# A change to a kernel

A Trainium2 kernel in raw Bass. Each change is traced through the code before it is run; then its result is given, and at the end why.

## The inputs

From the reference program:

~~~python
kernel_name = 'mk_decoder_postln_d1_seqx_r8_e1b203'
~~~

The reference program's inputs, by name, type and shape:

~~~text
x: float32 [1, 1024, 128]
ctx_1024: float32 [1, 6404, 128]
mask_SxS2_ik0: int32 [1024, 6404]
L0_attn_Wq: float32 [128, 128]
L0_attn_bq: float32 [128]
L0_attn_Wk: float32 [128, 8]
L0_attn_bk: float32 [8]
L0_attn_Wv: float32 [128, 8]
L0_attn_bv: float32 [8]
L0_attn_Wo: float32 [128, 128]
L0_attn_bo: float32 [128]
L0_xattn_Wq: float32 [128, 128]
L0_xattn_bq: float32 [128]
L0_xattn_Wk: float32 [128, 128]
L0_xattn_bk: float32 [128]
L0_xattn_Wv: float32 [128, 128]
L0_xattn_bv: float32 [128]
L0_xattn_Wo: float32 [128, 128]
L0_xattn_bo: float32 [128]
L0_ffn_router_w: float32 [8, 128]
L0_ffn_router_b: float32 [8]
L0_ffn_expert_w: float32 [8, 128, 128]
L0_ffn_expert_b: float32 [8, 128]
~~~

## The kernel

This version passes the check below. Parts that the changes do not touch are left out, as marked.

~~~python
from contextlib import ExitStack
import concourse.bass as bass
from concourse import mybir
F32 = mybir.dt.float32
F32R = mybir.dt.float32r
BF16 = mybir.dt.bfloat16
I32 = mybir.dt.int32
U32 = mybir.dt.uint32
U8 = mybir.dt.uint8
ALU = mybir.AluOpType
ACT = mybir.ActivationFunctionType
AX = mybir.AxisListType
ds = bass.ds
P = 128
D = 128
Q = 1024
QT = Q // P
HALF = Q // 2
# ... lines 19 to 21 left out
KS, KC = 1024, 256
SBLK, CBLK = KS // P, KC // P
NBLK = SBLK + CBLK
# ... lines 25 to 37 left out
UNITS = 16
SELF_U = 8
# ... lines 40 to 49 left out
SELF = UNITS * SELF_U
STEPS = SELF + UNITS * NBLK
ROWS = STEPS
KV = 108
def X(j, b):
    return SELF + NBLK * j + b
def place(s):
    return (s - SELF) // NBLK, (s - SELF) % NBLK
# ... lines 58 to 67 stand in the diff
        k = counts.get(kind, 0)
        at[key] = (kind, k, p % banks, order[p - banks][0] if p >= banks else None)
        counts[kind] = k + 1
    return at
def row_kind(r):
    return "mrow" if r >= SELF and (r - SELF) % RU >= SRU else "rt"
def col_kind(s):
    return "mcol" if s >= SELF and (s - SELF) % NBLK >= SBLK else "st"
rt_order = [(("row", r), "rt") for r in range(LEAD)]
st_order = []
for s_ in range(STEPS + 1):
# ... lines 79 to 81 left out
    st_order += [(n_, "mv" if n_ == "vm" else "st") for n_ in ST_JOBS.get(s_, ())]
    if s_ < STEPS:
        st_order += [((s_, f_), col_kind(s_)) for f_ in range(2)]
RT_AT, ST_AT = ring(rt_order, 2), ring(st_order, 3)
FREED = {"rt": ("rt_free", 0), "mrow": ("mrow_free", 1), "mk": ("mk_done", 1),
         "st": ("st_free", 0), "mcol": ("mexp", 1), "mv": ("mv_done", 1)}
PV = {s_: s_ + 1 if s_ < SELF else SELF + SBLK * place(s_)[0] + place(s_)[1] + 1
      for s_ in range(STEPS) if col_kind(s_) == "st"}
# ... lines 90 to 99 stand in the diff
    with ctx:
        def sb(name, shape, dt=F32):
            return ctx.enter_context(nc.sbuf_tensor(name, shape, dt))
        def ps(name, shape):
# ... lines 104 to 108 left out
        x = sb("x", [P, QT, D])
        xT = sb("xT", [P, Q])
        wq_s, wo_s = sb("wq_s", [P, D]), sb("wo_s", [P, D])
        wq_x, wk_x, wv_x, wo_x = (sb(n, [P, D]) for n in ("wq_x", "wk_x", "wv_x", "wo_x"))
        wk_s, wv_s = sb("wk_s", [P, DH]), sb("wv_s", [P, DH])
        bqrow, bkrow = sb("bqrow", [1, D]), sb("bkrow", [1, DH])
# ... lines 115 to 118 left out
        bk_x = sb("bk_x", [P, 1])
# ... lines 120 to 143 left out
        ctxn, ctxm = sb("ctxn", [P, KS]), sb("ctxm", [P, KC])
        mxs = sb("mxs", [P, 2, 2, QT])
        mxc = sb("mxc", [P, 2, 2 + NP, QT])
        finx = sb("finx", [P, QT])
# ... lines 148 to 150 left out
        aTr, aT = sb("aTr", [P, HALF]), sb("aT", [P, HALF])
        den, rden = sb("den", [64, P]), sb("rden", [64, P])
        xq_full, xq_low, xq_high = sb("xq_full", [P, HALF]), sb("xq_low", [P, HALF]), sb("xq_high", [P, HALF], F32R)
        wcol = sb("wcol", [P, 63], BF16)
        fl = sb("fl", [P, 2])
        sm = sb("sm", [P, 28])
        down = sb("down", [P, NP])
        steer = sb("steer", [1, 2], I32)
# ... lines 159 to 165 stand in the diff
        br = sb("br", [P, E])
        be = sb("be", [E, D])
        m0 = 2 * HALFT
        big = sb("big", [P, m0 + 3 * HALFT // 4 + KPAD // 2], I32)
# ... lines 170 to 179 left out
        we = big[:, s1_:s1_ + E * D].bitcast(F32).rearrange("p (e o) -> p e o", e=E)
# ... lines 181 to 185 left out
        def experts_room(first):
            room = big[:, first:first + 7 * HALF].bitcast(F32)
            return (room[:, 0:4 * HALF].rearrange("p (t e) -> p t e", e=4 * D),
                    room[:, 4 * HALF:6 * HALF].rearrange("p (t e) -> p t e", e=2 * D),
                    room[:, 6 * HALF:7 * HALF].rearrange("p (t e) -> p t e", e=D))
        e_prod, e_two, e_sum = zip(experts_room(0), experts_room(s2_))
        vroom = Vx[:, :, :, :].rearrange("p b h w -> p (b h w)")
        qfull, qlow, qhigh = vroom[:, 0:Q], vroom[:, Q:2 * Q], vroom[:, 2 * Q:3 * Q].bitcast(F32R)
        q0z = [vroom[:, (6 + h) * HALF:(7 + h) * HALF] for h in range(DIRECT)]
        q0hi = [vroom[:, (8 + h) * HALF:(9 + h) * HALF].bitcast(F32R) for h in range(DIRECT)]
        kz, khi = vroom[:, 5 * Q:6 * Q], vroom[:, 6 * Q:7 * Q].bitcast(F32R)
        coefT = prob[0:E, 1, :]
        be_rows = [prob[:, 3 + h, 0:HALF].rearrange("p (t d) -> p t d", d=D) for h in range(2)]
        outs = prob[:, 2, :].rearrange("p (t d) -> p t d", d=D)
        qd = {a: dram(f"qd_{a}", [2, DH, HEADS, Q]) for a in "sx"}
        kd, pd = dram("kd", [HEADS, PROD, KPAD]), dram("pd", [1, KUSE])
        od = {a: dram(f"od_{a}", [UNITS, 4, 32, 256]) for a in "sx"}
        RT = [ps(f"RT{n}", [P, Q]) for n in range(2)]
        ST = [ps(f"ST{n}", [P, 512]) for n in range(3)]
# ... lines 205 to 216 stand in the diff
        def S(name):
            return sems[name]
        block = ctx.enter_context(nc.Block())
# ... lines 220 to 222 left out
        def q_part(a, f, b, j0, j1):
            r, ph = PRODUCTS[f] + 2 * b * DH, j0 // 8
            return (Qs[r:r + 2 * DH, j0:j1, :].bitcast(F32),
                    qd[a].rearrange("p d (u f) q -> (p d) u f q", f=2)
                    [:, j0 - 8 * ph:j1 - 8 * ph, f, ph * HALF:(ph + 1) * HALF])
        def tokens(ph):
            return slice(ph * HALF, (ph + 1) * HALF)
# ... lines 230 to 233 left out
        def wait_count(eng, semaphore, value):
            eng.wait_ge(semaphore, value)
            eng.sem_inc(S("passed"), 1)
# ... lines 237 to 246 left out
        def _(sp):
            def load(dst, src, name):
                sp.dma_start(dst, src).then_inc(S(name), 16)
# ... lines 250 to 270 left out
            def o_rows(G):
                sp.wait_ge(S("o_copied"), G + 1)
                load(od["sx"[G // UNITS]][G % UNITS].rearrange("q r k -> (q r) k"), osb[:, G % 2, :], f"o_in{G % 2}")
            def o_back(a, ph, units):
# ... lines 275 to 277 left out
                if k > 1:
                    before = ("s0", "s1", "x0")[k - 2]
                    sp.wait_ge(S("rt_free"), number(RT_AT, before + " spread"))
# ... lines 281 to 291 left out
            def store_x_queries(ph):
                for k in range(2):
                    sp.wait_ge(S(("xq_high", "xq_low")[k]), ph + 1)
                    load(qd["x"][k].rearrange("d h q -> h d q")[:, :, tokens(ph)],
                         (xq_high[:, :].bitcast(F32), xq_low[:, :])[k], "xq_out")
            def gather_x_queries(ph, parts=range(4)):
# ... lines 298 to 302 left out
                sp.wait_ge(S("xq_out"), 32 * (ph + 1))
                if ph:
                    sp.wait_ge(S("xq_in"), 80 * ph)
# ... lines 306 to 308 left out
            def more_keys():
                sp.wait_ge(S("steered"), 1)
                n1 = sp.snap(sp.value_load(steer[0:1, 0:1], min_val=1, max_val=NP))
                with sp.Fori(0, n1) as i:
                    wait_count(sp, S("mk_done"), sp.snap(i + 2))
                    for b in range(4):
                        sp.dma_start(kd[:, b * DH:(b + 1) * DH, ds(sp.snap(i * KC + KS), KC)],
                                     (kx_hi[:, KS:KUSE].bitcast(F32), kx_lo[:, KS:KUSE])[b // 2]) \
                            .then_inc(S("kd_more"), 16)
            for h in range(2):
# ... lines 319 to 322 left out
                if h == 0:
                    sp.wait_ge(S("q_out"), 32)
# ... lines 325 to 327 left out
            for h in range(UNITS):
# ... lines 329 to 332 left out
                if h in (1, 2):
                    if h == 1:
                        sp.wait_ge(S("q_out"), 64)
# ... lines 336 to 354 left out
                if h == 4:
                    load(ctxn[:, :], t["ctxT"][:, KPAD - KS:KPAD], "ctx_in")
                if h in (6, 7, 8):
                    if h == 6:
                        sp.wait_ge(S("rt_free"), number(RT_AT, "k"))
                    for b in ((0,), (1, 2), (3,))[h - 6]:
                        load(kd[:, b * DH:(b + 1) * DH, 0:KS],
                             (khi.bitcast(F32), kz)[b // 2], "kd_out")
                if h == 9:
                    o_back("s", 0, 8)
                if h == 12:
                    store_x_queries(0)
                    gather_x_queries(0)
                if h == 13:
                    sp.wait_ge(S("pen_made"), 1)
# ... lines 370 to 381 stand in the diff
                if j in (0, 8):
                    o_rows(UNITS + j - 1)
                    o_back(*(("s", 1, 8) if j == 0 else ("x", 0, 8)))
# ... lines 385 to 394 left out
                if j == UNITS - 1:
                    o_back("x", 1, 6)
            def direct_rows(G, q1):
                sp.wait_ge(S("o_copied"), G + 1)
# ... lines 399 to 408 left out
            sp.wait_ge(S("stored"), 16 * QT)
        @block.gpsimd
        def _(pool):
# ... lines 412 to 449 left out
            def normalise(a, ph):
                k, w = NORMS[a, ph], tiles(ph)
                pool.wait_ge(S("var"), 4 * k)
                step(g_.tensor_scalar(rstd[:, w], mv[:, w, 1], EPS, None, ALU.add))
                g_.tensor_tensor(rstd[:, w], rstd[:, w], mhalf[:, :], ALU.pow).then_inc(S("std"), 1)
                pool.wait_ge(S("std"), k)
                for q in range(4 * ph, 4 * ph + 4):
                    g_.tensor_scalar(x[:, q, :], x[:, q, :], mv[:, q, 0:1], rstd[:, q:q + 1],
                                     ALU.subtract, ALU.mult).then_inc(S("xn"), 1)
            def split_max(G):
                pool.wait_ge(S("mx"), G + 1)
                if G:
                    pool.wait_ge(S("mx_turned"), G)
                parts = finx[:, :].rearrange("p (f t) -> p f t", f=2)
                g_.tensor_copy(mxh[:, :, 0, :], parts).then_inc(S("mx_part"), 1)
                pool.wait_ge(S("mx_part"), G + 1)
                g_.tensor_tensor(mxh[:, :, 1, :], parts, mxh[:, :, 0, :].bitcast(F32), ALU.subtract) \
                    .then_inc(S("mx_split"), 1)
            def low_x_queries(ph):
                pool.wait_ge(S("st_free"), number(ST_AT, f"s{ph} q"))
                if ph:
                    pool.wait_ge(S("xq_out"), 32 * ph)
                g_.tensor_tensor(xq_low[:, :], xq_full[:, :], xq_high[:, :].bitcast(F32), ALU.subtract) \
                    .then_inc(S("xq_low"), 1)
# ... lines 474 to 477 left out
            def next_bias(ph):
                pool.wait_ge(S("st_ready"), number(ST_AT, f"s{ph} turn"))
                add_bias(bo_sum[:, :], tiles(ph))
            pool.wait_ge(S("s_k_ready"), 1)
            for m in range(2):
                load_mask(m)
            pool.wait_ge(S("s_k_z"), 2)
            pool.wait_ge(S("s_k_hi"), 2)
            pool.wait_ge(S("s_k_stack"), 1)
# ... lines 487 to 496 left out
            for m in range(2 * QT):
                q, w = m // 2, m % 2
                if m in MAX_AHEAD:
                    split_max(MAX_AHEAD[m])
# ... lines 501 to 506 left out
                if m in MAX_BETWEEN:
                    split_max(MAX_BETWEEN[m])
                if q:
                    pool.wait_ge(S("mask_used"), m + 1)
                    g_.tensor_tensor(sums.bitcast(I32), sums.bitcast(I32), dead8.bitcast(I32), ALU.add) \
# ... lines 512 to 517 stand in the diff
                    pool.wait_ge(S("parts_known"), 1)
                    g_.tensor_copy((Kr, Kc)[m - 3][:, :], rowk[:, 2:3].to_broadcast([P, KUSE])).then_inc(S("k_clean"), 1)
                if m == 5:
                    for f in range(2):
                        g_.tensor_copy(sel[:, :, f, :, :], ident[0:64, 0:64].rearrange("p (u f j) -> p j f u", f=2, j=4)
                                       [:, :, f, :].unsqueeze(3).to_broadcast([64, 4, 8, DH])).then_inc(S("sel_made"), 1)
                if m == 6:
                    pool.wait_ge(S("in_bo"), 48)
                    add_bias(bo["s"][:, :], slice(0, QT))
                if m == 7:
                    pool.wait_ge(S("in_w"), 16 * 15)
                    g_.tensor_copy(bv_wide[:, :], bv_x[:, :].to_broadcast([P, P])).then_inc(S("bias_tile"), 1)
                if m == 13:
                    pool.wait_ge(S("q_out"), 64)
                    pool.wait_ge(S("kd_out"), 64)
                    g_.tensor_copy(Vx[:, :, :, DH:VW], real[:, :].unsqueeze(2).unsqueeze(3).to_broadcast([P, NB, HEADS, 1])) \
# ... lines 534 to 540 stand in the diff
            split_max(12)
            low_x_queries(0)
            pool.wait_ge(S("st_free"), number(ST_AT, "bias"))
            step(g_.tensor_tensor(bo_sum[:, :], bo_sum[:, :], bo["x"][:, :], ALU.add))
            next_bias(0)
            split_max(13)
            pool.wait_ge(S("steered"), 1)
            g_.tensor_scalar(penr, cdead, sc1[:, 0:1], None, ALU.mult).then_inc(S("pen_made"), 1)
# ... lines 549 to 561 left out
            def usual():
                def load_rows(U, part):
                    w = (slice(0, 512), slice(512, KS), slice(KS, KUSE))[part]
                    if U and part < 2:
                        pool.wait_ge(S("rt_ready"), number(RT_AT, ("row", SELF + RU * (U - 1) + (3, 7)[part])))
                    elif U:
                        pool.wait_ge(S("mrow_ready"), number(RT_AT, ("row", SELF + RU * (U - 1) + 9)))
# ... lines 569 to 571 left out
                def load_cols(j, half):
                    w = slice(half * KUSE // 2, (half + 1) * KUSE // 2)
                    if j and half == 0:
                        pool.wait_ge(S("st_ready"), number(ST_AT, (X(j - 1, 4), 1)))
                    elif j:
                        pool.wait_ge(S("mcol"), number(ST_AT, (X(j - 1, 9), 1)))
# ... lines 578 to 586 left out
                    g_.tensor_copy(vst[:, w, :, :], Vx[:, w, h:h + 2, :]).then_inc(S(f"vs{half}"), 1)
                pool.dma_start(ctxm[:, :], t["ctxT"][:, (NP - 1) * KC:NP * KC]).then_inc(S("mctx"), 16)
                load_rows(0, 0)
                load_rows(0, 1)
# ... lines 591 to 600 stand in the diff
                    load_rows(1, part)
                split_max(UNITS)
                load_rows(2, 0)
                for j in range(UNITS):
# ... lines 605 to 610 left out
                    if j + 1 < UNITS:
                        load_cols(j + 1, 0)
                        split_max(UNITS + j + 1)
# ... lines 614 to 679 left out
            pool.wait_ge(S("st_free"), number(ST_AT, "v1"))
# ... lines 681 to 688 left out
            def upper_experts(ph, q0, q1):
                pool.wait_ge(S("st_free"), number(ST_AT, f"u{4 * ph + q1 - 1}"))
                w = slice(q0, q1)
                add(e_two[ph][:, w, :], e_prod[ph][:, w, 0:2 * D], e_prod[ph][:, w, 2 * D:4 * D])
                add(e_sum[ph][:, w, :], e_two[ph][:, w, 0:D], e_two[ph][:, w, D:2 * D])
            pool.wait_ge(S("o_copied"), 2 * UNITS)
            for q in range(2, 4):
                pool.dma_start(aTr[P - DH - 64 * (1 - q // 2):P - 64 * (1 - q // 2), (q % 2) * 256:(q % 2 + 1) * 256],
                               osb[32 * q:32 * q + DH, 1, :]).then_inc(S("o_last"), 16)
            upper_experts(0, 0, 2)
            pool.wait_ge(S("st_free"), number(ST_AT, "b0"))
            pool.wait_ge(S("f_sum"), 4 * 4)
            add(x[:, 0:4, :], x[:, 0:4, :], be_rows[0])
            upper_experts(0, 2, 4)
            pool.wait_ge(S("xn"), 16)
            g_.tensor_tensor(x[:, 0:4, :], x[:, 0:4, :], e_sum[0][:, :, :], ALU.add).then_inc(S("bias_in"), 1)
            pool.wait_ge(S("f_var"), 4)
            step(g_.tensor_scalar(rstd[:, 0:4], mv[:, 0:4, 1], EPS, None, ALU.add))
            step(g_.tensor_tensor(rstd[:, 0:4], rstd[:, 0:4], mhalf[:, :], ALU.pow))
            for q in range(4):
                g_.tensor_scalar(outs[:, q, :], x[:, q, :], mv[:, q, 0:1], rstd[:, q:q + 1], ALU.subtract, ALU.mult) \
# ... lines 710 to 719 stand in the diff
            marked = [0]
            def mark(ins):
                marked[0] += 1
                ins.then_inc(S("dve_chain"), 1)
            def settle():
                dve.wait_ge(S("dve_chain"), marked[0])
            def ch(ins):
                mark(ins)
                settle()
            v.memset(wrow[:, :], 1.0).then_inc(S("warm"), 1)
            v.memset(orow[:, :], 1.0)
            mark(v.memset(Vs[:, :, :], 1.0))
# ... lines 732 to 738 left out
            v.tensor_copy(bkr[:, :, :], bkrow[:, :].unsqueeze(1).to_broadcast([1, 9, DH])) \
                .then_inc(S("w0_ready"), 1)
# ... lines 741 to 753 left out
            dve.sem_inc(S("parts_known"), 1)
# ... lines 755 to 764 left out
            dve.sem_inc(S("bias_moved"), 1)
            dve.wait_ge(S("s_k_ready"), 1)
            v.tensor_scalar(kz[:, 0:HALF], ST[1][:, :], rowk[:, 1:2], kcon[:, 0:1], ALU.mult, ALU.add) \
                .then_inc(S("s_k_z"), 1)
            dve.wait_ge(S("q0_hi"), 1)
            dve.wait_ge(S("q0_z"), 1)
            v.scalar_tensor_tensor(out=Qs[:, 0, :], in0=q0hi[0].bitcast(F32), scalar=rowk[:, 7:8], in1=q0z[0],
                                   op0=ALU.mult, op1=ALU.add).then_inc(S("q0_stack"), 1)
            dve.wait_ge(S("s_k_z"), 1)
            dve.wait_ge(S("s_k_hi"), 1)
            v.scalar_tensor_tensor(out=Kself[:, 0:HALF], in0=khi[:, 0:HALF].bitcast(F32), scalar=rowk[:, 6:7],
                                   in1=kz[:, 0:HALF], op0=ALU.mult, op1=ALU.add).then_inc(S("s_k_stack"), 1)
            dve.wait_ge(S("in_r"), 48)
            v.tensor_scalar(bq["s"][:, :], bq["s"][:, :], SCALE, None, ALU.mult).then_inc(S("bias_moved"), 1)
            def ready(key):
                dve.wait_ge(S("rt_ready"), number(RT_AT, key))
                return RT[RT_AT[key][2]]
            def freed(ins):
                ins.then_inc(S("rt_free"), 1)
# ... lines 784 to 787 left out
            def self_max(r):
# ... lines 789 to 793 left out
                if r == SELF_U:
                    dve.wait_ge(S("s_v_ready"), 1)
                    settle()
                    v.tensor_tensor(Vs[:, :, 0:DH], ST[2][:, 0:QT * DH].rearrange("p (b d) -> p b d", d=DH),
                                    bv_s[:, :].unsqueeze(1).to_broadcast([P, QT, DH]), ALU.add) \
                        .then_inc(S("vs_made"), 1)
                if u == SELF_U - 1:
                    dve.wait_ge(S("rt_free"), number(RT_AT, ("row", r)))
                    whole_max(h, mxs[:, h % 2, :, :])
            def max_of(bank, o, u):
                o = o.rearrange("p (f t) -> p f t", f=2)
                src = bank[:, :].rearrange("p (f k) -> p f k", f=2)
# ... lines 806 to 809 left out
            def cross_max(r):
# ... lines 811 to 813 left out
                if u < SRU:
                    freed(max_of(ready(("row", r)), mxc[:, U % 2, u // 4, :], u))
# ... lines 816 to 819 left out
                with dve.Fori(0, n1) as i:
                    for k in range(2):
                        wait_count(dve, S("mrow_ready"), dve.snap(done + i * 2 + (k + 1)))
                        max_of(RT[RT_AT["row", r + k][2]], mxc[:, U % 2, ds(dve.snap(i + 2), 1), :]
                               .rearrange("p o f -> p (o f)"), SRU + k).then_inc(S("mrow_free"), 1)
                dve.wait_ge(S("rt_free"), number(RT_AT, ("row", r - 1)))
                wait_count(dve, S("mrow_free"), dve.snap(n1 * (2 * U + 2) + 1))
                whole_max(UNITS + U, mxc[:, U % 2, :, :])
# ... lines 828 to 834 stand in the diff
                w = slice(KS, KUSE)
                src = RT[RT_AT["km"][2]][:, 0:KC]
                with dve.Fori(0, n1) as i:
                    wait_count(dve, S("mk_ready"), dve.snap(i + 1))
                    wait_count(dve, S("kd_more"), dve.snap(i * 64 + 1))
                    v.tensor_scalar(kx_hi[:, w], src, bk_x[:, 0:1], None, ALU.add).then_inc(S("mk_hi"), 1)
                    wait_count(dve, S("mk_hi"), dve.snap(i + 1))
                    v.scalar_tensor_tensor(out=kx_lo[:, w], in0=src, scalar=bk_x[:, 0:1], in1=kx_hi[:, w].bitcast(F32),
                                           op0=ALU.add, op1=ALU.subtract).then_inc(S("mk_done"), 1)
            def count_flags():
                M = ready("count")
                mark(v.tensor_scalar(cdead, M[:, 0:KC], 0.0, None, ALU.is_equal))
                mark(v.tensor_reduce(fl[:, 0:1], M[:, 0:KC], AX.X, ALU.max))
                dve.wait_ge(S("dve_chain"), marked[0] - 1)
                freed(v.scalar_tensor_tensor(out=cpart, in0=M[:, 0:KC], scalar=float(Q), in1=cdead,
                                             op0=ALU.is_equal, op1=ALU.add))
                dve.wait_ge(S("rt_free"), number(RT_AT, "count"))
# ... lines 852 to 856 left out
            def steering():
# ... lines 858 to 866 left out
                dve.wait_ge(S("rt_free"), number(RT_AT, "flags"))
# ... lines 868 to 876 left out
                dve.sem_inc(S("steered"), 1)
            def sums_back(k):
                dve.wait_ge(S("den_in"), (16, 32, 48, 96)[k - 1])
                v.reciprocal(rden[:, :], den[:, :]).then_inc(S("rden"), 1)
            def spread_rows(a, ph):
                dve.wait_ge(S("o_back"), (64, 128, 192, 352)[NORMS[a, ph] - 1])
                if (a, ph) == ("x", 1):
                    dve.wait_ge(S("o_last"), 32)
                freed(v.tensor_tensor(aT[:, :], aTr[:, :], ready(f"{a}{ph} spread")[:, 0:HALF], ALU.mult))
            def statistics(ph, name):
                for q in range(4 * ph, 4 * ph + 4):
                    mark(v.bn_stats(stat[:, q, :], x[:, q, :]))
                for q in range(4 * ph, 4 * ph + 4):
                    dve.wait_ge(S("dve_chain"), marked[0] - 3 + q - 4 * ph)
                    v.bn_aggr(mv[:, q, :], stat[:, q, :]).then_inc(S(name), 1)
            def residual(a, ph):
# ... lines 893 to 896 left out
                dve.wait_ge(S("rt_free"), number(RT_AT, f"{a}{ph} y"))
                statistics(ph, "var")
            def normalised(o, ph, name):
                for q in range(4 * ph, 4 * ph + 4):
                    v.tensor_scalar(o[:, q, :], x[:, q, :], mv[:, q, 0:1], rstd[:, q:q + 1],
                                    ALU.subtract, ALU.mult).then_inc(S(name), 1)
            def bc(a):
                return a.unsqueeze(2).to_broadcast([P, 4, E])
            def router_max(ph):
# ... lines 906 to 908 left out
                dve.wait_ge(S("rt_free"), number(RT_AT, f"x{ph} logits"))
# ... lines 910 to 916 left out
            def router_weights(ph):
# ... lines 918 to 921 left out
                v.tensor_tensor(lg[:, 5, w], lg[:, 4, w], bc(rsm[:, 3, w]), ALU.mult).then_inc(S("coef"), 1)
                dve.wait_ge(S("coef"), ph + 1)
            def lower_experts(k):
                bank = ready(f"e{k}")
                for e in range(4):
                    for r in range(2):
                        q = 2 * k + r
                        if e:
                            dve.wait_ge(S("f_sum"), 8 * k + 2 * e + r - 1)
                        v.scalar_tensor_tensor(
                            out=x[:, q, :], in0=bank[:, r * 512 + e * D:r * 512 + (e + 1) * D],
                            scalar=lg[:, 5, q, e:e + 1], in1=x[:, q, :],
                            op0=ALU.mult, op1=ALU.add).then_inc(S("f_sum"), 1)
                dve.wait_ge(S("f_sum"), 8 * k + 8)
                dve.sem_inc(S("rt_free"), 1)
            def last_upper_experts():
                bank = ready("u7")
                for e in range(4):
                    if e:
                        dve.wait_ge(S("f_sum"), 32 + e)
                    v.scalar_tensor_tensor(
# ... lines 943 to 948 stand in the diff
                if s == KV:
                    dve.wait_ge(S("steered"), 1)
                    n1 = dve.snap(dve.value_load(steer[0:1, 0:1], min_val=1, max_val=NP))
                    dve.sem_inc(S("mrow_free"), 1)
                    dve.sem_inc(S("kd_more"), 1)
                    more_keys()
                if r < SELF:
# ... lines 956 to 958 left out
                if s == 70:
                    dve.wait_ge(S("in_w"), 16 * 15)
                    mark(v.memset(downx[:, :], 0.0))
                    settle()
                    mark(v.tensor_copy(downx[:, 0:NP], down[:, :]))
                    v.tensor_scalar(bq["x"][:, :], bq["x"][:, :], SCALE, None, ALU.mult).then_inc(S("bias_moved"), 1)
# ... lines 965 to 996 left out
                    lower_experts(1)
            sums_back(4)
            spread_rows("x", 1)
# ... lines 1000 to 1006 stand in the diff
            router_weights(1)
# ... lines 1008 to 1027 stand in the diff
            ch(v.reciprocal(rstd[:, 4:8], rstd[:, 4:8]))
            normalised(outs, 1, "out_done")
        @block.scalar
        def _(act):
            def first_query(h):
                act.wait_ge(S("q0_ready"), h + 1)
                src = (ST[0], O)[h]
                nc.scalar.activation(q0hi[h], src[:, :], ACT.Identity, bias=qrep[:, h:h + 1], scale=SCALE) \
                    .then_inc(S("q0_hi"), 1)
                nc.scalar.activation(q0z[h], src[:, :], ACT.Identity, bias=qcon[:, h:h + 1], scale=rowk[:, 8:9]) \
                    .then_inc(S("q0_z"), 1)
            def ready(key):
                act.wait_ge(S("st_ready"), number(ST_AT, key))
                return ST[ST_AT[key][2]]
            def freed(ins):
                ins.then_inc(S("st_free"), 1)
# ... lines 1044 to 1049 left out
            def copy_o(G):
                act.wait_ge(S("pv"), SELF_U * (G + 1))
# ... lines 1052 to 1055 left out
                nc.scalar.copy(osb[:, G % 2, :], O[:, 0:256]).then_inc(S("o_copied"), 1)
            def turned_x(a, ph):
                bank = ready(f"{a}{ph} turn")
                if a == "s" and ph == 0:
                    act.wait_ge(S("s_v_ready"), 1)
                freed(nc.scalar.copy(xT[:, tokens(ph)], bank[:, :]))
            def x_queries(ph):
                bank = ready(f"s{ph} q")
                act.wait_ge(S("bias_moved"), 3)
                if ph:
                    act.wait_ge(S("xq_out"), 32 * ph)
                nc.scalar.activation(xq_high[:, :], bank[:, :], ACT.Identity, bias=bq["x"][:, 0:1], scale=SCALE) \
                    .then_inc(S("xq_high"), 1)
                freed(nc.scalar.activation(xq_full[:, :], bank[:, :], ACT.Identity, bias=bq["x"][:, 0:1], scale=SCALE))
# ... lines 1070 to 1076 stand in the diff
                bank = ST[ST_AT["vm"][2]]
                with act.Fori(0, n1) as i:
                    wait_count(act, S("mv_ready"), act.snap(i + 1))
                    nc.scalar.copy(Vx[:, ds(act.snap(i * CBLK + SBLK), CBLK), :, 0:DH],
                                   bank[:, 0:CBLK * D].rearrange("p (b h d) -> p b h d", h=HEADS, d=DH)) \
# ... lines 1082 to 1110 left out
            nc.scalar.copy(Qs[:, 8:UNITS, :].rearrange("p h q -> p (h q)"),
                           zerof[:, 0:1].to_broadcast([P, 8 * HALF])).then_inc(S("q_clean"), 1)
            act.wait_ge(S("bias_moved"), 1)
            first_query(0)
            for h in range(2):
                act.wait_ge(S("s_k_ready"), h + 1)
                act.wait_ge(S("s_k_z"), 1)
                nc.scalar.activation(khi[:, tokens(h)], ST[1 + h][:, :], ACT.Identity, bias=krep[:, 0:1]) \
                    .then_inc(S("s_k_hi"), 1)
            nc.scalar.activation(kz[:, HALF:Q], ST[2][:, :], ACT.Identity, bias=kcon[:, 0:1], scale=rowk[:, 1:2]) \
                .then_inc(S("s_k_z"), 1)
            first_query(1)
            act.wait_ge(S("bias_moved"), 2)
            for h in range(2):
                act.wait_ge(S("q_ready"), h + 1)
                nc.scalar.activation(qhigh[:, tokens(h)], ST[h][:, :], ACT.Identity, bias=bq["s"][:, 0:1], scale=SCALE) \
                    .then_inc(S("q_high"), 1)
                nc.scalar.activation(qfull[:, tokens(h)], ST[h][:, :], ACT.Identity, bias=bq["s"][:, 0:1], scale=SCALE) \
                    .then_inc(S("q_full"), 1)
            max_copy(0, 2)
            n1 = None
# ... lines 1132 to 1145 stand in the diff
                    more_values()
                if s == X(2, 3):
                    turned_x("s", 1)
                if s == X(2, 6):
                    x_queries(1)
                if s == X(10, 3):
                    turned_x("x", 0)
# ... lines 1153 to 1155 left out
                if s in TURN:
                    max_copy(TURN[s])
# ... lines 1158 to 1173 left out
            def std(ph, ready_name, count, name):
                act.wait_ge(S(ready_name), count)
                act.wait_ge(S("cst"), 6)
                nc.scalar.activation(rstd[:, tiles(ph)], mv[:, tiles(ph), 1], ACT.Sqrt, bias=eps[:, 0:1]) \
                    .then_inc(S(name), 1)
            def biases(ph):
                freed(nc.scalar.copy(coefT[:, tokens(ph)], ready(f"c{ph}")[0:E, :]))
            def biases_out(ph):
                freed(nc.scalar.copy(be_rows[ph], ready(f"b{ph}")[:, :].rearrange("p (t d) -> p t d", d=D)))
            biases(0)
            upper_part(0)
            upper_part(1)
            biases_out(0)
            act.preload_act_table(ACT.Sqrt)
# ... lines 1188 to 1201 stand in the diff
            for q in (5, 7):
                act.wait_ge(S("out_done"), q % 4 + 1)
                act.dma_start(out.rearrange("(t p) d -> p t d", p=P)[:, q, :], outs[:, q, :]).then_inc(S("stored"), 16)
        @block.tensor
        def _(pe):
            mmul = nc.tensor.matmul
            pe.sem_inc(S("mexp"), 1)
            pe.sem_inc(S("mpv"), CBLK)
            pe.sem_inc(S("mkv"), 1)
            pe.sem_inc(S("mk_done"), 1)
            pe.sem_inc(S("mv_done"), 1)
# ... lines 1213 to 1218 left out
            def rt_place(key, chunks=False):
                kind, k, bank, prior = RT_AT[key]
                if prior is not None and not (chunks and RT_AT[prior][0] != "rt"):
                    free(*RT_AT[prior][0:2])
                return RT[bank]
            def st_place(key, chunks=False):
                kind, k, bank, prior = ST_AT[key]
                if prior is not None and not (chunks and ST_AT[prior][0] != "st"):
                    free(*ST_AT[prior][0:2])
                return ST[bank]
            def rt_done(ins):
                ins.then_inc(S("rt_ready"), 1)
            def st_done(ins):
                ins.then_inc(S("st_ready"), 1)
# ... lines 1233 to 1243 left out
            def project_values_s(b0, b1):
                if b0 == 0:
                    pe.wait_ge(S("in_r"), 48)
                    pe.wait_ge(S("s_k_stack"), 2)
                for b in range(b0, b1):
                    mm = mmul(ST[2][:, b * DH:(b + 1) * DH], xT[:, b * P:(b + 1) * P], wv_s[:, :], start=True, stop=True)
                if b1 == QT:
                    mm.then_inc(S("s_v_ready"), 1)
# ... lines 1252 to 1269 left out
            def add_values(v, slot, G=None):
                if G:
                    pe.wait_ge(S("o_copied"), G)
# ... lines 1273 to 1276 left out
            def self_row(r, f):
                h, u = r // SELF_U, r % SELF_U
                c2, q = u // 4, u % 4
                if f:
                    if u == 0:
                        have_queries(h)
                    if r == 0:
                        pe.wait_ge(S("s_k_stack"), 1)
                    if r == 4:
                        pe.wait_ge(S("s_k_stack"), 2)
# ... lines 1287 to 1300 left out
            def self_values(c):
                g, b = c // SELF_U, c % SELF_U
                if c == 0:
                    pe.wait_ge(S("vs_made"), 1)
                pe.wait_ge(S("st_free"), number(ST_AT, (c, 1)))
# ... lines 1306 to 1329 left out
            def last_keys():
                pe.wait_ge(S("in_w"), 16 * 15)
                pe.wait_ge(S("ctx_in"), 16)
                rt_done(keys_into(rt_place("k"), ctxn, KS))
            def last_values(k):
                st_done(values_into(st_place(f"v{k}"), ctxn, 4 * k, 4 * k + 4))
            def bias_product():
                o = st_place("bias")
                pe.wait_ge(S("bias_tile"), 1)
                pe.wait_ge(S("in_w"), 16 * 15)
                st_done(mmul(o[:, 0:D], bv_wide[:, :], wo_x[:, :], start=True, stop=True))
            def spread(a, ph):
                o = rt_place(f"{a}{ph} spread")
                pe.wait_ge(S("sel_made"), 2)
                pe.wait_ge(S("rden"), NORMS[a, ph])
# ... lines 1345 to 1348 left out
            def project_out(a, ph, w):
                o = rt_place(f"{a}{ph} y")
                pe.wait_ge(S("rt_free"), number(RT_AT, f"{a}{ph} spread"))
# ... lines 1352 to 1354 left out
            def turn_x(a, ph):
                o = st_place(f"{a}{ph} turn")
                pe.wait_ge(S("xn"), 4 * NORMS[a, ph])
# ... lines 1358 to 1360 left out
            def have_turned(a, ph):
                pe.wait_ge(S("st_free"), number(ST_AT, f"{a}{ph} turn"))
# ... lines 1363 to 1366 left out
            def logits(ph):
# ... lines 1368 to 1373 left out
            def lower_experts(k):
# ... lines 1375 to 1379 left out
                rt_done(mm)
            def upper_experts(q):
                o = rt_place("u7") if q == 7 else st_place(f"u{q}")
                pe.wait_ge(S("we_in"), 16)
                mm = mmul(o[:, 0:4 * D], xT[:, q * P:(q + 1) * P], we[:, 4:8, :].rearrange("p e o -> p (e o)"),
                          start=True, stop=True)
                (rt_done if q == 7 else st_done)(mm)
            def turned_weights(ph):
                o = st_place(f"c{ph}")
                pe.wait_ge(S("coef"), ph + 1)
                for q in range(4):
# ... lines 1391 to 1402 stand in the diff
            pe.wait_ge(S("w0_ready"), 1)
            for f in range(2):
                r = slice(64 * f, 64 * f + 64)
# ... lines 1406 to 1412 left out
            for h in range(2):
# ... lines 1414 to 1416 left out
                mm.then_inc(S("s_k_ready"), 1)
            pe.wait_ge(S("bias_moved"), 1)
            project_q0(1)
            for r in range(LEAD):
                if r == SELF_U:
                    pe.wait_ge(S("q0_z"), 2)
                if r == SELF_U + 2:
                    pe.wait_ge(S("vs_made"), 1)
# ... lines 1425 to 1431 left out
                elif r < SELF_U:
                    project_values_s(2 * r - SELF_U, 2 * r - SELF_U + 2)
                else:
                    warm_up(O, 2)
            for s in range(KV):
                if s == 66:
                    bias_product()
                if s == 86:
# ... lines 1440 to 1447 stand in the diff
                self_col(s, 0)
                self_row(s + LEAD, 0)
                self_col(s, 1)
                if s == 42:
                    last_keys()
                if s == 76:
                    spread("s", 0)
# ... lines 1455 to 1460 left out
                if s in TURN:
                    pe.wait_ge(S("mx_copied"), TURN[s] + 1)
# ... lines 1463 to 1488 left out
            def cross(gen):
# ... lines 1490 to 1496 left out
                def row(r, f):
                    U, u = (r - SELF) // RU, (r - SELF) % RU
                    if f:
                        if u == 0 and U % 8 == 0:
                            pe.wait_ge(S("xq_in"), 80 * (U // 8 + 1))
# ... lines 1502 to 1508 left out
                    if not f:
                        mm.then_inc(S("rt_ready" if u < SRU else "mrow_ready"), 1)
# ... lines 1511 to 1513 left out
                def more_rows(U, before):
                    with pe.Fori(0, n1) as i:
                        have_rows(pe.snap(n * U + i + 2))
                        done = pe.snap(n1 * U + i)
                        pe.wait_ge(S("rt_free"), before)
# ... lines 1519 to 1546 left out
                def more_cols(j, before):
                    with pe.Fori(0, n1) as i:
                        have_cols(pe.snap(n * j + i + 2))
                        done = pe.snap((n1 * j + i) * (2 * CBLK))
                        pe.wait_ge(S("st_free"), before)
                        pe.wait_ge(S("mexp"), pe.snap(done + 1))
                        for k in range(2 * CBLK):
# ... lines 1554 to 1556 left out
                            col_product(ST[ST_AT[s, k % 2][2]], j, SBLK + k // 2, k % 2, True).then_inc(S("mcol"), 1)
# ... lines 1558 to 1563 left out
                def chunks():
                    if not gen:
                        pe.wait_ge(S("mctx"), 16)
                        values_into(st_place("vm"), ctxm, 0, CBLK).then_inc(S("mv_ready"), 1)
                        keys_into(rt_place("km"), ctxm, KC).then_inc(S("mk_ready"), 1)
                        return
                    with pe.Fori(0, n1) as i:
# ... lines 1571 to 1573 left out
                        pe.wait_ge(S("rt_free"), number(RT_AT, ("row", KV + LEAD - 1)))
                        pe.wait_ge(S("st_free"), number(ST_AT, (KV - 1, 1)))
                        values_into(ST[ST_AT["vm"][2]], ctxm, 0, CBLK).then_inc(S("mv_ready"), 1)
                        keys_into(RT[RT_AT["km"][2]], ctxm, KC).then_inc(S("mk_ready"), 1)
# ... lines 1578 to 1580 left out
                for s in range(KV, STEPS):
# ... lines 1582 to 1616 left out
                    if s in TURN:
                        pe.wait_ge(S("mx_copied"), TURN[s] + 1)
# ... lines 1619 to 1626 left out
            def finish():
                turned_weights(0)
                upper_experts(0)
                upper_experts(1)
                expert_biases(0)
                spread("x", 1)
                upper_experts(2)
                project_out("x", 1, wo_x)
                upper_experts(3)
                warm_up(st_place("x1 turn"), 12)
                turn_x("x", 1)
                logits(1)
                lower_experts(2)
                upper_experts(4)
# ... lines 1641 to 1649 stand in the diff
            with pe.Else():
                cross(True)
                finish()
def kernel(**inputs):
# ... lines 1654 to 1680 left out
~~~

## The check

Each version is built for the chip and then run in the instruction-level simulator with its race detector on. The run must end, and the outputs must be finite and agree with the reference within bounds. A version can fail by a data race, a semaphore race, a deadlock, NaN or inf, wrong values, a read of memory that it has not written, or a refusal by the build. The simulator fills memory that was never written with NaN and refuses most reads of bytes that still belong to an earlier tile.

## Change 1, to the kernel above

~~~diff
--- before.py
+++ after.py
@@ -58,10 +58,10 @@
 RT_JOBS = {42: ("k",), 76: ("s0 spread",), 79: ("s0 y",), 94: ("count",), 99: ("flags",), KV - 1: ("km",),
            X(1, 3): ("s1 spread",), X(1, 5): ("s1 y",), X(9, 3): ("x0 spread",), X(9, 5): ("x0 y",),
            X(10, 6): ("x0 logits",), X(14, 6): ("e0",), X(15, 1): ("e1",),
-           STEPS: ("x1 spread", "x1 y", "x1 logits", "e2", "e3", "u7")}
-ST_JOBS = {66: ("bias",), 86: ("s0 turn",), 88: ("s0 q",), 90: ("v0",), 92: ("v1",), KV: ("vm",),
+           STEPS: ("x1 spread", "x1 y", "x1 logits", "e2", "e3", "u7", "b1")}
+ST_JOBS = {44: ("v0",), 46: ("v1",), 66: ("bias",), 86: ("s0 turn",), 88: ("s0 q",), KV: ("vm",),
            X(2, 3): ("s1 turn",), X(2, 6): ("s1 q",), X(10, 3): ("x0 turn",),
-           STEPS: ("c0", "u0", "u1", "b0", "u2", "u3", "x1 turn", "u4", "c1", "u5", "b1", "u6")}
+           STEPS: ("c0", "u0", "u1", "b0", "u2", "u3", "x1 turn", "u4", "c1", "u5", "u6")}
 def ring(order, banks):
     at, counts = {}, {}
     for p, (key, kind) in enumerate(order):
@@ -90,10 +90,11 @@
 def number(at, key):
     kind, k, bank, prior = at[key]
     return k + 1
-TURN = {**{SELF_U * g - 5: g for g in range(1, UNITS)}, SELF - 3: UNITS,
+TURN = {**{SELF_U * g - 6: g for g in range(1, UNITS)}, SELF - 3: UNITS,
         **{X(j, 7): UNITS + 1 + j for j in range(UNITS - 1)}}
-MAX_AHEAD = {0: 0, 2: 2, 6: 5, 9: 7, 14: 10}
-MAX_BETWEEN = {0: 1, 3: 3, 4: 4, 7: 6, 10: 8, 12: 9}
+MAX_AHEAD = {0: 0, 2: 2, 6: 5, 9: 7}
+MAX_BETWEEN = {0: 1, 3: 3, 4: 4, 7: 6, 10: 8, 15: 11}
+MAX_BEHIND = {11: 9, 13: 10}
 NORMS = {("s", 0): 1, ("s", 1): 2, ("x", 0): 3, ("x", 1): 4}
 def decoder_layer(nc, t, out):
     ctx = ExitStack()
@@ -159,7 +160,7 @@
         sc1 = sb("sc1", [P, 8])
         stat = sb("stat", [P, QT, 6])
         mv = sb("mv", [P, QT, 2])
-        rstd = sb("rstd", [P, QT])
+        rstd, shift = sb("rstd", [P, QT]), sb("shift", [P, 4])
         lg = sb("lg", [P, 6, QT, E])
         rsm = sb("rsm", [P, 4, QT])
         wr = sb("wr", [P, E])
@@ -205,12 +206,12 @@
         O = ps("O", [P, 512])
         sems = {n_: sem(n_) for n_ in (
             "in_xT in_w0 in_r in_w in_bo pool_step cst q_clean pen_rows bias_ready bias_moved parts_known "
-            "w0_ready warm sel_made s_k_ready s_k_hi s_k_z s_k_stack s_v_ready vs_made "
+            "w0_ready warm sel_made k_hi s_k_ready s_k_hi s_k_z s_k_stack s_v_ready vs_made "
             "q0_ready q0_hi q0_z q0_stack q_ready q_full q_high q_low q_out q_in0 q_in "
             "mask_in0 mask_in1 mask_used mask_added mask_counts flags steered pen_made pen_out pen_in "
             "ctx_in kd_out kd_more k_clean vx_ones kr0 kr1 kr2 kc0 kc1 vs0 vs1 mx_init x_bias bias_tile dve_chain "
             "rt_ready rt_free st_ready st_free pv mx mx_part mx_split mx_turned mx_copied max_in0 max_in1 "
-            "o_copied o_in0 o_in1 o_back o_last den_in rden var std xn xq_high xq_low xq_out xq_in "
+            "o_copied o_in0 o_in1 o_back o_last den_in rden var std std1 xn xq_high xq_low xq_out xq_in "
             "mkv mctx mk_hi mk_ready mk_done mv_ready mv_done mrow_ready mrow_free mcol mexp mpv rows_done cols_done "
             "grow_in grow_ready gcol_in gcol_ready passed "
             "we_in shifted router_exp coef coefT bias_copied bias_in f_sum f_var f_std out0_done out_done stored").split()}
@@ -370,12 +371,12 @@
                     for k, c in enumerate((*range(CHUNKS - 4, CHUNKS), CHUNKS - 5)):
                         load(pd[:, k * KC:(k + 1) * KC], penr[32 * (c % 4) + c // 4:32 * (c % 4) + c // 4 + 1, :], "pen_out")
                 if h == 14:
-                    more_keys()
                     sp.wait_ge(S("pen_out"), 16 * 5)
                     sp.wait_ge(S("k_clean"), 2)
                     for k_ in (Kr, Kc):
                         load(k_[PENROWS[0]:PENROWS[1] + 1:PENROWS[1] - PENROWS[0], :].bitcast(F32),
                              pd.to_broadcast([2, KUSE]), "pen_in")
+                    more_keys()
             o_rows(UNITS - 2)
             max_rows(UNITS)
             for j in range(UNITS):
@@ -512,6 +513,8 @@
                         .then_inc(S("mask_added"), 1)
                 else:
                     pool.sem_inc(S("mask_added"), 1)
+                if m in MAX_BEHIND:
+                    split_max(MAX_BEHIND[m])
                 if m + 2 < 2 * QT:
                     load_mask(m + 2)
                 if m in (3, 4):
@@ -534,7 +537,6 @@
                         .then_inc(S("vx_ones"), 1)
                 if m == 9:
                     g_.memset(mxc[:, :, :, :], LOWEST).then_inc(S("mx_init"), 1)
-            split_max(11)
             normalise("s", 0)
             pool.wait_ge(S("mask_added"), 2 * QT)
             g_.tensor_copy(acc, acc8).then_inc(S("mask_counts"), 1)
@@ -591,10 +593,10 @@
                 split_max(14)
                 load_cols(0, 0)
                 stage_v(0, 0)
+                split_max(15)
                 pool.wait_ge(S("kd_more"), 65)
                 load_rows(0, 2)
                 load_cols(0, 1)
-                split_max(15)
                 pool.wait_ge(S("mv_done"), 2)
                 stage_v(0, 1)
                 for part in range(3):
@@ -710,10 +712,9 @@
                     .then_inc(S("out0_done"), 1)
             upper_experts(1, 0, 1)
             upper_experts(1, 1, 2)
-            pool.wait_ge(S("st_free"), number(ST_AT, "b1"))
-            g_.tensor_tensor(be_rows[1][:, 0:2, :], be_rows[1][:, 0:2, :], e_sum[1][:, 0:2, :], ALU.add).then_inc(S("bias_in"), 1)
+            pool.sem_inc(S("bias_in"), 1)
             upper_experts(1, 2, 3)
-            g_.tensor_tensor(be_rows[1][:, 2, :], be_rows[1][:, 2, :], e_sum[1][:, 2, :], ALU.add).then_inc(S("bias_in"), 1)
+            pool.sem_inc(S("bias_in"), 1)
         @block.vector
         def _(dve):
             v = nc.vector
@@ -828,7 +829,7 @@
             def last_keys():
                 dve.wait_ge(S("in_w"), 16 * 15)
                 src = ready("k")[:, 0:KS]
-                ch(v.tensor_scalar(khi, src, bk_x[:, 0:1], None, ALU.add))
+                dve.wait_ge(S("k_hi"), 1)
                 freed(v.scalar_tensor_tensor(out=kz, in0=src, scalar=bk_x[:, 0:1], in1=khi.bitcast(F32),
                                              op0=ALU.add, op1=ALU.subtract))
             def more_keys():
@@ -943,6 +944,7 @@
                         out=x[:, 7, :], in0=bank[:, e * D:(e + 1) * D], scalar=lg[:, 5, 7, 4 + e:5 + e], in1=x[:, 7, :],
                         op0=ALU.mult, op1=ALU.add).then_inc(S("f_sum"), 1)
                 dve.wait_ge(S("f_sum"), 36)
+                dve.sem_inc(S("rt_free"), 1)
             n1 = None
             for s in range(-LEAD, STEPS):
                 r = s + LEAD
@@ -1000,7 +1002,8 @@
             residual("x", 1)
             dve.wait_ge(S("std"), 4)
             ch(v.reciprocal(rstd[:, 4:8], rstd[:, 4:8]))
-            normalised(x, 1, "xn")
+            v.scalar_tensor_tensor(out=shift[:, :], in0=mv[:, 4:8, 0], scalar=-1.0, in1=rstd[:, 4:8],
+                                   op0=ALU.mult, op1=ALU.mult).then_inc(S("std1"), 1)
             dve.wait_ge(S("bias_in"), 1)
             statistics(0, "f_var")
             router_max(1)
@@ -1008,20 +1011,20 @@
             lower_experts(2)
             lower_experts(3)
             last_upper_experts()
+            freed(v.tensor_tensor(x[:, 4:8, :], x[:, 4:8, :], ready("b1")[:, 0:HALF].rearrange("p (t d) -> p t d", d=D), ALU.add))
+            dve.wait_ge(S("rt_free"), number(RT_AT, "b1"))
             dve.wait_ge(S("bias_in"), 2)
-            v.tensor_tensor(x[:, 4:6, :], x[:, 4:6, :], be_rows[1][:, 0:2, :], ALU.add).then_inc(S("f_sum"), 1)
-            v.tensor_tensor(x[:, 7, :], x[:, 7, :], be_rows[1][:, 3, :], ALU.add).then_inc(S("f_sum"), 1)
+            v.tensor_tensor(x[:, 4:6, :], x[:, 4:6, :], e_sum[1][:, 0:2, :], ALU.add).then_inc(S("f_sum"), 1)
+            mark(v.bn_stats(stat[:, 7, :], x[:, 7, :]))
             dve.wait_ge(S("f_sum"), 37)
             for q in (4, 5):
                 mark(v.bn_stats(stat[:, q, :], x[:, q, :]))
-            dve.wait_ge(S("f_sum"), 38)
-            mark(v.bn_stats(stat[:, 7, :], x[:, 7, :]))
             dve.wait_ge(S("bias_in"), 3)
-            v.tensor_tensor(x[:, 6, :], x[:, 6, :], be_rows[1][:, 2, :], ALU.add).then_inc(S("f_sum"), 1)
+            v.tensor_tensor(x[:, 6, :], x[:, 6, :], e_sum[1][:, 2, :], ALU.add).then_inc(S("f_sum"), 1)
             settle()
             for q in (4, 5, 7):
                 v.bn_aggr(mv[:, q, :], stat[:, q, :]).then_inc(S("f_var"), 1)
-            dve.wait_ge(S("f_sum"), 39)
+            dve.wait_ge(S("f_sum"), 38)
             ch(v.bn_stats(stat[:, 6, :], x[:, 6, :]))
             v.bn_aggr(mv[:, 6, :], stat[:, 6, :]).then_inc(S("f_var"), 1)
             dve.wait_ge(S("f_std"), 1)
@@ -1070,7 +1073,7 @@
             def last_values(k):
                 bank = ready(f"v{k}")
                 if k == 0:
-                    act.wait_ge(S("vx_ones"), 1)
+                    act.wait_ge(S("q_out"), 64)
                 freed(nc.scalar.copy(Vx[:, 4 * k:4 * k + 4, :, 0:DH],
                                      bank[:, :].rearrange("p (b h d) -> p b h d", h=HEADS, d=DH)))
             def more_values():
@@ -1132,14 +1135,18 @@
             for s in range(STEPS):
                 G = s // SELF_U if s < SELF else UNITS + (s - SELF) // NBLK
                 first = s % SELF_U == 0 if s < SELF else (s - SELF) % NBLK == 0
+                if s == 43:
+                    act.wait_ge(S("rt_ready"), number(RT_AT, "k"))
+                    act.wait_ge(S("in_w"), 16 * 15)
+                    nc.scalar.activation(khi, RT[RT_AT["k"][2]][:, 0:KS], ACT.Identity, bias=bk_x[:, 0:1]).then_inc(S("k_hi"), 1)
+                if s in (44, 46):
+                    last_values((s - 44) // 2)
                 if s == 66:
                     freed(nc.scalar.copy(bo_sum[:, :], ready("bias")[:, 0:D]))
                 if s == 86:
                     turned_x("s", 0)
                 if s == 88:
                     x_queries(0)
-                if s in (90, 92):
-                    last_values((s - 90) // 2)
                 if s == KV:
                     act.wait_ge(S("steered"), 1)
                     n1 = act.snap(act.value_load(steer[0:1, 0:1], min_val=1, max_val=NP))
@@ -1188,14 +1195,17 @@
             upper_part(2)
             upper_part(3)
             std(1, "var", 16, "std")
+            act.wait_ge(S("std1"), 1)
+            for q in range(4, 8):
+                nc.scalar.activation(x[:, q, :], x[:, q, :], ACT.Identity, bias=shift[:, q - 4:q - 3], scale=rstd[:, q:q + 1]) \
+                    .then_inc(S("xn"), 1)
+            turned_x("x", 1)
             act.preload_act_table(ACT.Exp)
-            turned_x("x", 1)
             act.wait_ge(S("shifted"), 2)
             nc.scalar.activation(lg[:, 2, tiles(1)], lg[:, 1, tiles(1)], ACT.Exp).then_inc(S("router_exp"), 1)
             upper_part(4)
             biases(1)
             upper_part(5)
-            biases_out(1)
             upper_part(6)
             act.preload_act_table(ACT.Sqrt)
             std(1, "f_var", 8, "f_std")
@@ -1391,12 +1401,12 @@
                     mm = nc.tensor.transpose(o[0:E, q * P:(q + 1) * P], lg[:, 5, 4 * ph + q, :], ident[:, :])
                 st_done(mm)
             def expert_biases(ph):
-                o = st_place(f"b{ph}")
+                o = rt_place("b1") if ph else st_place("b0")
                 pe.wait_ge(S("st_free"), number(ST_AT, f"c{ph}"))
                 for q in range(4):
                     mm = mmul(o[:, q * D:(q + 1) * D], coefT[:, (4 * ph + q) * P:(4 * ph + q + 1) * P], be[:, :],
                               start=True, stop=True)
-                st_done(mm)
+                (rt_done if ph else st_done)(mm)
             pe.wait_ge(S("warm"), 1)
             warm_up(RT[0], 12)
             pe.wait_ge(S("cst"), 7)
@@ -1440,8 +1450,8 @@
                     turn_x("s", 0)
                 if s == 88:
                     project_x_queries(0)
-                if s in (90, 92):
-                    last_values((s - 90) // 2)
+                if s in (44, 46):
+                    last_values((s - 44) // 2)
                 if s in TURN:
                     turn_max(TURN[s])
                 self_row(s + LEAD, 1)
@@ -1641,9 +1651,9 @@
                 turned_weights(1)
                 lower_experts(3)
                 upper_experts(5)
+                upper_experts(6)
+                upper_experts(7)
                 expert_biases(1)
-                upper_experts(7)
-                upper_experts(6)
             with pe.If(slow == 0):
                 cross(False)
                 finish()
~~~

### Trace

**Step 1, the hunks.**
- Job tables: "v0"/"v1" move from steps 90/92 to 44/46; "b1" moves from the ST ring to the end of the RT ring.
- TURN: `SELF_U * g - 5` becomes `- 6`. MAX tables: 9, 10 and 11 move, MAX_BEHIND is new, and the trailing `split_max(11)` goes.
- `shift` [P,4] and semaphores `k_hi`, `std1` are new.
- SP: pen_in loads precede `more_keys()`.
- Pool: `split_max(15)` precedes the `kd_more` wait; the two be_rows[1] adds become bare `sem_inc`.
- DVE: khi is no longer written there; `rt_free` gains an inc for u7; x1 normalisation becomes `shift`; the tail adds b1 from RT and e_sum[1].
- ACT: writes khi at step 43, last_values at 44/46, the x1 normalise; `biases_out(1)` is removed.
- PE: last_values at 44/46; tail order u5, u6, u7, b1.

**Step 2, ring order in the tail.** RT order is x1 spread, x1 y, x1 logits, e2, e3, u7, b1. PE issues spread, project_out, logits, lower 2, lower 3, u7, b1, the same order. With two banks, b1 follows e3 and u7 follows e2; both are freed by `dve.sem_inc(S("rt_free"), 1)` in lower_experts. b1's free number counts u7, so u7 must increment too, and `last_upper_experts` now does, after `f_sum` 36. ST order ends x1 turn, u4, c1, u5, u6. PE issues u4, c1, u5, u6; ACT frees upper 4, biases(1), upper 5, upper 6. Every count agrees.

**Step 3, b1.** Does coefT exist when PE reads it? `pe.wait_ge(S("st_free"), number(ST_AT, "c1"))` follows ACT's copy. The output is 512 fp32, one bank. DVE reads it with one PSUM input, after `ready("b1")`. x[:,4:8] is complete by f_sum 36: lower 3 ends at 32 and the four u7 terms reach 36. After the add, the wait on `rt_free` for b1 settles it before the next x read.

**Step 4, f_sum and f_var.** x[4:6] takes e_sum[1][0:2], giving 37; bn_stats of 4 and 5 waits 37. x[6] takes e_sum[1][2], giving 38, and its bn_stats waits 38. Row 7 needs only b1 plus its u7 terms, both in. f_var is 4 + 3 + 1 = 8, as `std(1, "f_var", 8, ...)` asks. Old numbers 38/39 have no remaining printed user.

**Step 5, bare pool increments.** Can `pool.sem_inc(S("bias_in"), 1)` fire before e_sum lands? A sequencer increment signals no completion by itself. The second `add` in upper_experts reads e_two written by the first, so `add` must carry its own completion wait; its definition is not printed. With that the increment follows the data.

**Step 6, the ACT normalise.** DVE settles the reciprocal, then computes shift = (mean × -1) × rstd, signalling std1. ACT gives x·rstd + shift, which is (x - mean)·rstd. Scale and bias are [128,1] fp32 SBUF operands, legal for ScalarE. xn rises by 4 to 16. Is there a cycle? Pool waits xn 16, DVE waits bias_in 1, ACT waits only std1, issued before DVE waits. DVE's later reads of x[4:8] follow `x1 logits`, which PE issues after the xn wait in turn_x. ACT's later overwrite of rstd[4:8] follows its own reads and the long chain through f_var. Identity stays available in the Sqrt set: the Trainium skill's ScalarE page says cheap functions are filler in every set.

**Step 7, khi from ACT.** ACT at 43 waits `rt_ready` for k and in_w, and writes khi = vroom[6Q:7Q]. Old readers of khi are the self key stacks; PE passed `s_k_stack` 2 at row 4 before issuing k, so those reads are over. DVE waits k_hi before reading the same RT banks, so the two engines never share them at once. rt_free for k comes after the DVE pass, and SP's kd_out loads wait on it. PE issues k at the end of step 42 and DVE's k_hi wait is met by ACT once its step 42 work is done.

**Step 8, values at 44/46.** HEADS and DH lines are left out; qd's shapes and the 8 units per phase suggest 16 heads of 8, so VW = 9 and a block is 144 floats. Blocks 0..7 then cover floats 0..1151 of Vx, which is qfull and the first 128 of qlow. khi and kz start at 5120, untouched. The new wait `q_out` 64 means all query stores finished, and qfull's last read fed qlow. PE already waited ctx_in and in_w in last_keys at 42.

**Step 9, what the vx_ones wait used to give.** ACT's vx_ones wait also implied kd_out 64. more_values writes blocks from 8 up, over khi and kz. In `usual()` the mctx DMA is issued by Pool after its m == 13 `kd_out` wait, PE waits mctx, then mv_ready reaches ACT; the order holds. Ones and values occupy disjoint columns. Pool's stage_v reads the ones Pool wrote: did `st_free` v1 cover that? No longer, but split_max(11) at m = 15 waits on `mx_part` from a later Pool instruction. Each Q7 core works its share in order, so the ones are complete.

**Step 10, split order.** Sequence by m: 0,1 | 2 | 3 | 4 | 5 (m6) | 6 (m7) | 7 (m9) | 8 (m10) | 9 behind m11 | 10 behind m13 | 11 between m15 | 12. It stays consecutive, each moved one earlier than before. Split 15 needs mx 16 (row 127); DVE's more_keys ahead of it needs SP and PE, nothing Pool does after split 15. Pool's rows for chunk parts are needed later than row 127.

**Step 11, TURN one step earlier.** For g = 1, turn_max runs at s = 2 and needs row 15, while rows issued so far end at 1 + LEAD; LEAD ≥ 14 is required. LEAD is left out. The old tables need 13 (s = 125, row 137, also), and `self_row(s + LEAD)` up to s = 107 allows at most 20. At exactly 13 the old version would have no slack for the max chain, so a larger value is likely. For g = 10 at s = 74, split 10 needs mask_used 14; the lines that raise it are left out. The splits were moved earlier to match. TURN at 42 meets the k job: turn_max, then rows, then last_keys, while ACT reaches 43 after max_copy(6); no cycle in printed lines.

**Step 12, SP.** The pen_in block waits pen_out and k_clean, neither of which depends on more_keys; pen_made follows steered. The swap is harmless. `shift` adds 16 bytes.

**Step 13, weighing.** No printed line gives a fault. The riskiest new access is ACT's khi write, closed by `rt_ready` for k after PE's `s_k_stack` 2. The residual risk is a deadlock from the earlier TURN against unseen LEAD or mask timing. The forecast is a pass.

Verdict before the run: it passes the check (chance of passing: 80 in 100).

### Result

The version passed the check. It also gave the right result on a Trainium2 chip.

## Why change 1 passed

A near version deadlocked:

~~~text
DeadlockException: Deadlock detected!
simulate(): machine quiescent with 5 timeline(s) still parked — deadlock:
  The program has branches, so an instruction said to be still to come may never run.
  Core 0: DVE is stuck at I-5799 (EventSemaphore, just before kernel.py:1016): rt_free (Sem160) is 274 and must be >= 275. Everything found on this core that adds to it has run; DVE I-5797 (TensorTensor, kernel.py:1013) is the last in program order.
  Core 0: SP is stuck at I-364 (DMACopy, kernel.py:250): out_done (Sem216) is 0 and must be >= 1. DVE I-5818 (TensorScalarPtr, kernel.py:902) would add 1, but comes 12 instructions after I-5799, where DVE is stuck; 3 more instructions would add to it.
[cut]
~~~

From that version to this one:

~~~diff
--- before.py
+++ after.py
@@ -945,4 +945,5 @@
                         op0=ALU.mult, op1=ALU.add).then_inc(S("f_sum"), 1)
                 dve.wait_ge(S("f_sum"), 36)
+                dve.sem_inc(S("rt_free"), 1)
             n1 = None
             for s in range(-LEAD, STEPS):
~~~

The easiest place to break was the RT ring's free count. `ring` numbers every "rt" job, so `number(RT_AT, "b1")` counts u7 as well. While u7 was last, nothing printed waited for its release. Now b1 follows it, and DVE waits `dve.wait_ge(S("rt_free"), number(RT_AT, "b1"))` after its own `freed(...)`. The line that keeps this right is `dve.sem_inc(S("rt_free"), 1)` after `dve.wait_ge(S("f_sum"), 36)`.

The near version lacks only that line. Its DVE stops with `rt_free` at 274 against 275. The message says everything found that adds to it has run, the last being the TensorTensor I-5797, likely the b1 add. One increment is missing, and SP is then stuck waiting for `out_done`. PE needed no u7 release: b1's prior in a two-bank ring is e3, which `lower_experts(3)` frees.

The rule comes from the code: a numbered wait needs one increment from every earlier job of its kind. The increment is safely placed, since f_sum 36 comes from completed u7 reads. PE fills b1 behind the c1 copy, and DVE adds it only after `ready("b1")`. The other new writes are ordered too: ACT writes khi after `rt_ready` for k, and DVE reads it after `k_hi`.

The trace in hindsight. The forecast was right. Step 2 decided it, noting that b1's number counts u7 and that `last_upper_experts` now increments.

Step 4 is false in "Old numbers 38/39 have no remaining printed user": `dve.wait_ge(S("f_sum"), 38)` remains, now met by the x[6] add; only 39 is gone. Step 10 is false in "each moved one earlier than before": splits 0 to 8 and 12 keep their places; of splits 0 to 12 only 9, 10 and 11 move.

Step 5 rested on the unseen `add`, step 8 on left-out HEADS and DH, and step 11 on the unseen LEAD and mask schedule, with "a larger value is likely" a guess. The pass settles that the earlier TURN does not deadlock on the path that ran, and the chip run gave the right result.

To carry over. When a job is appended to a counted ring after one of its kind that used to be last, check that the former last job now increments the free semaphore, because any wait for the new job's number counts it.
